# A change to a kernel

A Trainium2 kernel in Tile for eight cores. Each change is traced through the code before it is run; then its result is given, and at the end why.

## The inputs

From the reference program:

~~~python
kernel_name = 'mk_seq_postln_d1_jaxref_r8_4a5c0c'
_drawn_inputs = setup_float32
def setup_float32(seed: int=0):
    np.random.seed(seed)
    _w = jnp.asarray
    def _L0_attn_setup():
        import jax, jax.numpy as jnp
        import numpy as np
        B, T, C, NF = (8, 256, 128, 64)
        EPS = 1e-06
        def mmnorm(x):
            return x / (jnp.max(jnp.abs(x), axis=-1, keepdims=True) + EPS)
        def _scanner(y, x, freq_W, freq_b, out_W, out_b):
            z = jnp.concatenate([y, x], axis=-1)
            f = z @ freq_W + freq_b
            z = jnp.concatenate([jnp.sin(f), jnp.cos(f)], -1) @ out_W + out_b
            return mmnorm(z)
        key = jax.random.key(0)
        ks = jax.random.split(key, 8)
        def w(k, shape, fan_in):
            return jax.random.normal(k, shape, jnp.float32) * (1.0 / np.sqrt(fan_in))
        return {'x': jax.random.normal(ks[0], (B, T, C), jnp.float32), 'attn_W': w(ks[1], (C, 2 * C), C), 'attn_b': jnp.zeros((2 * C,), jnp.float32), 'freq_W': w(ks[2], (2 * C, NF), 2 * C), 'freq_b': jnp.zeros((NF,), jnp.float32), 'out_W': w(ks[3], (2 * NF, C), 2 * NF), 'out_b': jnp.zeros((C,), jnp.float32), 'proj_W': w(ks[4], (C, C), C), 'proj_b': jnp.zeros((C,), jnp.float32), 'identity': jax.random.uniform(ks[5], (C,), jnp.float32)}
    _L0_attn_in = _L0_attn_setup()
    def _L0_ffn_setup():
        import jax, jax.numpy as jnp
        import numpy as np
        TOP_K = 2
        key = jax.random.key(0)
        k1, k2, k3, k4 = jax.random.split(key, 4)
        B, S, H, I, E = (2, 256, 128, 512, 8)
        return {'hidden_states': jax.random.normal(k1, (B, S, H), jnp.float32), 'gate_w': jax.random.normal(k2, (E, H), jnp.float32) * 0.02, 'gate_up_proj': jax.random.normal(k3, (E, 2 * I, H), jnp.float32) * 0.02, 'down_proj': jax.random.normal(k4, (E, H, I), jnp.float32) * 0.02}
    _L0_ffn_in = _L0_ffn_setup()
    _d = {'L0_attn_x': _L0_attn_in['x'], 'L0_attn_attn_W': _L0_attn_in['attn_W'], 'L0_attn_attn_b': _L0_attn_in['attn_b'], 'L0_attn_freq_W': _L0_attn_in['freq_W'], 'L0_attn_freq_b': _L0_attn_in['freq_b'], 'L0_attn_out_W': _L0_attn_in['out_W'], 'L0_attn_out_b': _L0_attn_in['out_b'], 'L0_attn_proj_W': _L0_attn_in['proj_W'], 'L0_attn_proj_b': _L0_attn_in['proj_b'], 'L0_attn_identity': _L0_attn_in['identity'], 'L0_ffn_gate_w': _L0_ffn_in['gate_w'], 'L0_ffn_gate_up_proj': _L0_ffn_in['gate_up_proj'], 'L0_ffn_down_proj': _L0_ffn_in['down_proj']}
    _x0 = _d['L0_attn_x']
    _d['L0_attn_x'] = jax.random.normal(jax.random.fold_in(jax.random.key(0), 1), (8, 512, 128), dtype=_x0.dtype)
    del _x0
    return _d
def setup_float32(seed=0):
    import zlib
    import numpy as np
    out = dict(_drawn_inputs(seed))
    spreads = {'L0_attn_attn_b': (0.0, 0.1),
     'L0_attn_freq_b': (0.0, 0.1),
     'L0_attn_out_b': (0.0, 0.1),
     'L0_attn_proj_b': (0.0, 0.1)}
    factors = {'L0_ffn_gate_w': 7.786, 'L0_ffn_gate_up_proj': 6.804, 'L0_ffn_down_proj': 6.815}
    for name, (base, spread) in spreads.items():
        noise = np.random.default_rng([zlib.crc32(name.encode()), seed]).standard_normal(out[name].shape)
        drawn = base * np.exp(spread * noise) if base else spread * noise
        out[name] = jnp.asarray(drawn.astype(out[name].dtype))
    for name, factor in factors.items():
        out[name] = (out[name] * factor).astype(out[name].dtype)
    return out
def setup_inputs():
    return {k: jnp.asarray(v).astype(jnp.bfloat16) for k, v in setup_float32(0).items()}
~~~

## The kernel

This version passes the check below. Parts that the changes do not touch are left out, as marked.

~~~python
import math
from contextlib import ExitStack
import concourse.bass as bass
import concourse.tile as tile
from concourse import masks, mybir
from concourse.libnrt import (
    PhysicalAddress,
    get_dma_mask_from_physical,
    logical_to_physical_core_id,
)
A = mybir.AluOpType
F = mybir.ActivationFunctionType
DT = mybir.dt
X = mybir.AxisListType.X
INV2PI = 1.0 / (2.0 * math.pi)
TWO_PI = 6.2831845
MAGIC = 12582912.0
SHIFT = 192.0
EPS_MM = 1e-6
EPS_LN = 1e-5
C = 128
T = 512
NCH = 4
E = 8
P = 128
HINTS = {
# ... lines 27 to 118 left out
    "ve_0@act": (9, 0), "ve_1@act": (-44, 0), "ve_2@act": (30, 0), "ve_3@act": (-25, 180), "wT@pool": (28, 0),
    "wd@dve": (-32, 0), "wm_0_0@dve": (-48, -30), "wm_0_1@dve": (41, -60), "wm_1_0@dve": (12, 0),
    "wm_1_1@dve": (-12, 0), "wm_2_0@dve": (20, 0), "wm_2_1@dve": (-37, 0), "wz@dve": (-25, 0),
    "x1T_0@act": (-30, -30), "x1T_1@act": (-31, 0), "x1T_2@act": (35, 0), "x1T_3@act": (48, -90), "x1_0@dve": (31, 0),
    "x1_1@act": (19, 120), "x1_2@dve": (-22, 0), "x1_3@act": (50, 0), "xT_0@dve": (6, 120), "xT_1@dve": (12, -120),
# ... lines 124 to 134 left out
    "z_0_0": (-15, 0), "z_0_1": (51, 0), "z_0_2": (-44, 0), "z_0_3": (-39, 0), "z_8_0": (-30, 0), "z_8_1": (15, -60),
    "z_8_2": (-18, 0), "z_8_3": (-17, 0), "z_x_0": (-37, -60), "z_x_1": (3, -30), "z_x_2": (17, 0), "z_x_3": (-3, 0),
    "zb_0_0": (4, -90), "zb_0_1": (-31, 0), "zb_0_2": (-15, -30), "zb_0_3": (-15, 0), "zb_8_0": (16, -60),
    "zb_8_1": (84, 0), "zb_8_2": (-24, -120), "zb_8_3": (1, 0), "zb_x_0": (1, 0), "zb_x_2": (-1, 0),
    "zl0@dve": (30, 0), "zl_0@dve": (36, 0), "zl_1@dve": (18, 0),
}
def kind(eng, r, w, alloc, mode):
    if eng.startswith("dma") or not w:
        return None
    ty, *ix = w[0]
    if ty in ("f", "kk", "sc", "zu", "m", "me", "r", "u", "dg") and len(ix) == 2:
        k, c = ix
        if ty == "f":
            ty = "fb" if alloc else "K" if r[0][0] == "kk" else "fs" if r[0][-1] == c else "fp"
        if ty == "zu":
            ty = "zb" if alloc else "z"
        return f"{ty}_{k if mode or k in (0, 8) else 'x'}_{c}"
    return "_".join(map(str, w[0])) + ("a" if alloc else "") + "@" + eng
class Order:
    LAT = {
# ... lines 155 to 157 left out
        "pool": {"pe": 75, "dve": 72, "act": 72, "pool": 75},
    }
    def __init__(self, bufs):
        self.ops, self.bufs = [], bufs
        self.writer, self.readers = {}, {}
    def add(self, eng, occ, prio, fn, r=(), w=(), alloc=None, lag=0, post=0):
        dp, dl = HINTS.get(kind(eng, r, w, alloc, 0), (0, 0))
        prio, lag = prio + dp, max(0, lag + dl)
        o = dict(eng=eng, occ=occ, prio=prio, fn=fn, deps=set(), alloc=[alloc] if alloc else [], i=len(self.ops),
                 toks=set(r) | set(w), lag=lag, post=post, start=None)
        for t in r:
            if t in self.writer:
                o["deps"].add(self.writer[t])
        for t in w:
            if t in self.writer:
                o["deps"].add(self.writer[t])
            o["deps"].update(self.readers.get(t, ()))
        for t in r:
            self.readers.setdefault(t, []).append(o["i"])
        for t in w:
            self.writer[t] = o["i"]
            self.readers[t] = []
        o["deps"].discard(o["i"])
        self.ops.append(o)
    def end(self, d, eng):
        d = self.ops[d]
        return d["start"] + d["occ"] + self.LAT.get(d["eng"], {}).get(eng, 0) + d["post"]
    def run(self):
        users = {}
        for o in self.ops:
            for t in o["toks"]:
                users.setdefault(t, []).append(o["i"])
        held = {p: [] for p in self.bufs}
        free = {}
# ... lines 192 to 224 left out
    def issue(self):
        for o in self.order:
            o["fn"]()
def input_shard_spec():
    ax = ("core_a", "core_b", "hbm")
    return {
        "L0_attn_x": (ax, None, None),
        "L0_ffn_gate_up_proj": (ax, None, None),
        "L0_ffn_down_proj": (ax, None, None),
    }
def kernel(tc, ins, outs):
    nc = tc.nc
    f32, f16, bf16 = DT.float32, DT.float16, DT.bfloat16
    out = outs[0]
    x_d = ins["L0_attn_x"]
    PE = nc.tensor
# ... lines 241 to 248 left out
    ):
        S = Order({"A": 3, "B": 3, "C": 2, "s": 6, "hh": 6})
        t = {}
        def load(eng, key, dst, src, arrival):
            eng.dma_start(out=dst, in_=src)
            S.add("dma_" + key, arrival, 0, lambda: None, w=[("in", key)])
        x_tok = cst.tile([P, NCH, C], bf16, name="x_tok")
        xv = x_d[0].rearrange("(c p) d -> p c d", p=P)
        aW = cst.tile([P, 2 * C], bf16, name="aW")
        oW = cst.tile([P, C], bf16, name="oW")
        fW = cst.tile([P, 2, 64], bf16, name="fW")
        ab = cst.tile([P, 2], bf16, name="ab")
        zcol = cst.tile([P, 2], bf16, name="zcol")
        fbrow = cst.tile([1, 64], bf16, name="fbrow")
        gup_n = cst.tile([P, 2, 4 * C], bf16, name="gup_n")
        dn_n = cst.tile([P, 4 * P], bf16, name="dn_n")
        pW = cst.tile([P, C], bf16, name="pW")
        pbc = cst.tile([P, 1], bf16, name="pbc")
        gw = cst.tile([E, C], bf16, name="gw")
        load(nc.sync, "x0", x_tok[:, 0:2], xv[:, 0:2], 2500)
        load(nc.scalar, "aW", aW[:], ins["L0_attn_attn_W"][:, :], 2900)
        load(nc.sync, "fW", fW[:], ins["L0_attn_freq_W"][:, :].rearrange("(a p) f -> p a f", p=P), 3100)
        load(nc.scalar, "oW", oW[:], ins["L0_attn_out_W"][:, :], 3400)
        load(nc.sync, "x1", x_tok[:, 2:4], xv[:, 2:4], 3800)
        load(nc.sync, "fb", fbrow[:], ins["L0_attn_freq_b"][:].unsqueeze(0), 4300)
        load(
            nc.sync, "gup", gup_n[:],
            ins["L0_ffn_gate_up_proj"][0].rearrange("(s p j) h -> p s (j h)", s=2, p=P), 6500,
        )
        load(nc.sync, "dn", dn_n[:], ins["L0_ffn_down_proj"][0], 7500)
        load(nc.sync, "pW", pW[:], ins["L0_attn_proj_W"][:, :], 8200)
        load(nc.sync, "pb", pbc[:], ins["L0_attn_proj_b"][:].unsqueeze(1), 8800)
        load(nc.sync, "gw", gw[:], ins["L0_ffn_gate_w"][:, :], 9400)
        def psum(key, pool, shape, dtype=f32):
            p, tag = {"A": (pA, "zu"), "B": (pB, "f"), "C": (pC, "c")}[pool]
            t[key] = p.tile(shape, dtype, name="_".join(map(str, key)), tag=tag)
            return t[key]
        def sb(key, shape, dtype=f32, tag=None, pool=None):
            t[key] = (pool or fp).tile(shape, dtype, name="_".join(map(str, key)), tag=tag or str(key[0]))
            return t[key]
        MM = lambda n: n * 0.515
        id16 = cst.tile([P, P], f16, name="id16")
        idb = cst.tile([P, P], bf16, name="idb")
        nid16 = cst.tile([P, P], f16, name="nid16")
        nidb = cst.tile([P, P], bf16, name="nidb")
        jc = cst.tile([P, P], f16, name="jc")
        nhalf = cst.tile([P, 1], f32, name="nhalf")
        warm = cst.tile([P, 1], f32, name="warm")
        one0 = cst.tile([P, P], f16, name="one0")
        fones = cst.tile([P, 2 * P], f16, name="fones")
        zl = cst.tile([P, P], f16, name="zl")
        brow = cst.tile([P, 256], f16, name="brow")
        fbl = cst.tile([P, 2, 64], f16, name="fbl")
        recv = [cst.tile([P, E - 1, 2, C], bf16, name=f"recv{h}") for h in range(2)]
        wT = cst.tile([P, E, 12, P], bf16, name="wT")
        wd = cst.tile([P, 2, 2, 64], f16, name="wd")
        abf = cst.tile([P, 2], f32, name="abf")
        xT = cst.tile([P, T], bf16, name="xT")
        qT = cst.tile([P, T], f16, name="qT")
        fbf = cst.tile([1, 2, 64], f32, name="fbf")
        oWT = cst.tile([P, P], f16, name="oWT")
        rzu = cst.tile([P, 256], f16, name="rzu")
        vT = cst.tile([P, T], f32, name="vT")
        xpb = cst.tile([P, NCH, C + 1], f16, name="xpb")
        gwT = cst.tile([P, E], bf16, name="gwT")
        wmine = cst.tile([P, 12, P], bf16, name="wmine")
        V = nc.vector
        def dve(occ, fn, r=(), w=(), prio=-100, **k):
            S.add("dve", occ, prio, fn, r=r, w=w, **k)
        with tc.manual_schedule(engines={mybir.EngineType.Pool}):
            masks.make_identity(nc, id16[:])
            load(nc.gpsimd, "id", zcol[:, 1:2], ins["L0_attn_identity"][:].unsqueeze(1), 3000)
            load(nc.gpsimd, "ob", zcol[:, 0:1], ins["L0_attn_out_b"][:].unsqueeze(1), 3500)
            load(nc.gpsimd, "ab", ab[:], ins["L0_attn_attn_b"][:].rearrange("(a p) -> p a", p=P), 3900)
            for h in range(2):
                nc.gpsimd.memset(recv[h][:], 0.0)
        S.add("pool", 600, -100, lambda: None, w=[("id",)], post=100)
        S.add("pool", 4700, -100, lambda: None, r=[("id",)], w=[("recv",)])
        dve(10, lambda: V.memset(nhalf[:], -0.5), w=[("nhalf",)])
        S.add("act", 1400, -100, lambda: nc.scalar.activation(warm[:], nhalf[:], F.Silu), r=[("nhalf",)])
        dve(74, lambda: V.memset(one0[:], 0.0), w=[("o0",)])
        dve(141, lambda: V.memset(fbl[:], 0.0), w=[("fbl0",)])
        dve(141, lambda: V.memset(fbl[96:97], SHIFT), r=[("fbl0",)], w=[("fbl96",)])
        dve(74, lambda: V.memset(zl[:], 0.0), w=[("zl0",)])
        dve(141, lambda: V.memset(brow[:], 0.0), w=[("brow0",)])
        dve(141, lambda: V.memset(fones[:], 0.0), w=[("fo0",)])
        for i, (row, sl) in enumerate(((0, slice(0, 256)), (32, slice(0, 256)), (64, slice(0, P)), (96, slice(0, 256)))):
            dve(200, lambda row=row, sl=sl: V.memset(fones[row : row + 1, sl], 1.0), r=[("fo0",)], w=[("fones", i)])
        fones_r = [("fones", i) for i in range(4)]
        dve(141, lambda: V.memset(one0[0:1, :], 1.0), r=[("o0",)], w=[("one0",)])
        dve(102, lambda: V.tensor_copy(out=idb[:], in_=id16[:]), r=[("id",)], w=[("idb",)])
        dve(102, lambda: V.tensor_scalar(out=nid16[:], in0=id16[:], scalar1=-1.0, scalar2=None, op0=A.mult), r=[("id",)], w=[("nid",)])
        dve(102, lambda: V.tensor_copy(out=nidb[:], in_=nid16[:]), r=[("nid",)], w=[("nidb",)], prio=-40)
        dve(102, lambda: V.tensor_scalar(out=jc[:], in0=id16[:], scalar1=-1.0 / C, scalar2=None, op0=A.add), r=[("id",)], w=[("jc",)], prio=-30)
        dve(10, lambda: V.memset(xpb[:, :, C : C + 1], math.sqrt(EPS_LN * C)), w=[("xr1",)], prio=-30)
        dve(240, lambda: V.tensor_scalar(
            out=wd[:], in0=fW[:].unsqueeze(2).broadcast_to([P, 2, 2, 64]), scalar1=INV2PI, scalar2=None, op0=A.mult),
            r=[("in", "fW")], w=[("wd",)])
        wabf = wd[:, :, 0, :]
        dve(70, lambda: V.tensor_copy(out=zl[:, 64:65], in_=zcol[:, 1:2]), r=[("in", "id"), ("zl0",)], w=[("zl", 1)])
        dve(70, lambda: V.tensor_copy(out=zl[:, 0:1], in_=zcol[:, 0:1]), r=[("in", "ob"), ("zl0",)], w=[("zl", 0)])
        dve(70, lambda: V.tensor_copy(out=abf[:], in_=ab[:]), r=[("in", "ab")], w=[("abf",)])
        for h in range(2):
            dve(102, lambda h=h: V.tensor_scalar(
                out=fbf[:, h, :], in0=fbrow[:], scalar1=INV2PI, scalar2=0.25 * h, op0=A.mult, op1=A.add),
                r=[("in", "fb")], w=[("fbf", h)])
        dve(135, lambda: V.tensor_copy(out=fbl[0:1], in_=fbf[:]), r=[("fbf", 0), ("fbf", 1), ("fbl0",)], w=[("fblh",)])
        dve(202, lambda: V.tensor_sub(out=fbl[32:33], in0=fbf[:], in1=fbl[0:1]), r=[("fblh",)], w=[("fbll",)])
        def b_pe():
            b = psum(("b",), "A", [P, 256])
            PE.matmul(b[:, 0:C], zl[:], wabf, start=True, stop=True, skip_group_check=True)
            PE.matmul(b[:, C : 2 * C], zl[:], id16[:], start=False, stop=True, skip_group_check=True)
        S.add("pe", 220, -100, b_pe, r=[("zl", 0), ("zl", 1), ("wd",), ("id",)], w=[("b",)], alloc=("A", ("b",)))
        dve(198, lambda: V.tensor_copy(
            out=fbl[64:65], in_=t["b",][64:65, 0:64].unsqueeze(1).broadcast_to([1, 2, 64])), r=[("b",), ("fbl0",)], w=[("fbli",)])
        S.add("act", 158, -100, lambda: nc.scalar.copy(out=brow[0:1, 0:C], in_=t["b",][0:1, C : 2 * C]), r=[("b",), ("brow0",), ("fbli",)], w=[("brow", 0)])
        S.add("act", 158, -100, lambda: nc.scalar.copy(out=brow[0:1, C : 2 * C], in_=t["b",][0:1, 0:C]), r=[("b",), ("brow0",), ("fbli",)], w=[("brow", 1)])
        brow_r = [("brow", 0), ("brow", 1), ("one0",)]
        fblf = fbl[:].rearrange("p a f -> p (a f)")
        fbl_r = [("fblh",), ("fbll",), ("fbli",), ("fbl96",)] + fones_r
        def xT_pe(h):
            ps = psum(("xp_", h), "C", [P, 256], bf16)
            for c in range(2):
                PE.transpose(ps[:, c * P : (c + 1) * P], x_tok[:, h * 2 + c, :], idb[:])
        def q_pe(h):
            PE.matmul(psum(("q", h), "B", [P, 256])[:], aW[:, 0:C], xT[:, h * 256 : h * 256 + 256], start=True, stop=True)
        for h in range(2):
            hs = slice(h * 256, h * 256 + 256)
            S.add("pe", 214, -100 + h, lambda h=h: xT_pe(h), r=[("in", f"x{h}"), ("idb",)], w=[("xp_", h)], alloc=("C", ("xp_", h)))
            S.add("dve", 331, -100 + h, lambda h=h, hs=hs: V.tensor_copy(out=xT[:, hs], in_=t["xp_", h][:]), r=[("xp_", h)], w=[("xT", h)])
            S.add("pe", 213, -100 + h, lambda h=h: q_pe(h), r=[("xT", h), ("in", "aW")], w=[("q", h)], alloc=("B", ("q", h)))
            S.add("act", 358, -100 + h, lambda h=h, hs=hs: nc.scalar.activation(qT[:, hs], t["q", h][:], F.Identity, bias=abf[:, 0:1]),
                  r=[("q", h), ("abf",)], w=[("qT", h)])
        wz = cst.tile([P, P], f16, name="wz")
        dve(74, lambda: V.memset(wz[:], 0.0), w=[("wz",)], prio=-300)
        def filler(i, n, pool="C"):
            ps = psum(("fill", i), pool, [P, P])
            for _ in range(n):
                PE.matmul(ps[:], wz[:], wz[:], start=True, stop=True, skip_group_check=True)
        for i in range(17):
            S.add("pe", 214, 900 + i, lambda i=i: filler(i, 2), r=[("wz",)], w=[("fill", i)], alloc=("C", ("fill", i)))
        S.add("pe", 107, -80, lambda: PE.transpose(psum(("oWp",), "C", [P, P], bf16)[:], oW[:], idb[:]), r=[("in", "oW"), ("idb",)], w=[("oWp",)], alloc=("C", ("oWp",)))
        S.add("act", 158, -80, lambda: nc.scalar.copy(out=oWT[:], in_=t["oWp",][:]), r=[("oWp",)], w=[("oWT",)])
        dve(102, lambda: V.tensor_copy(out=rzu[:, 0:C], in_=oW[:]), r=[("in", "oW")], w=[("rzu", 0)], prio=-80)
        S.add("pe", 107, -80, lambda: PE.matmul(psum(("mp",), "C", [P, P])[:], oWT[:], wabf, start=True, stop=True), r=[("oWT",), ("wd",)], w=[("mp",)], alloc=("C", ("mp",)))
        S.add("act", 158, -80, lambda: nc.scalar.copy(out=rzu[:, C:256], in_=t["mp",][:]), r=[("mp",)], w=[("rzu", 1)])
        rzu_r = [("rzu", 0), ("rzu", 1)]
        def phys(arm, r):
            return logical_to_physical_core_id(arm.logical - arm.logical % 8 + r, arm.node_id_4, trn_type="TRN2")
# ... lines 398 to 404 left out
        def w_pe(g):
            ps = psum(("tw", g), "C", [P, 4, P], bf16 if g < 2 else f32)
            for j in range(4):
                if g < 2:
                    PE.transpose(ps[:, j, :], gup_n[:, g, j * C : (j + 1) * C], idb[:])
                else:
                    PE.matmul(
                        ps[:, j, :], dn_n[:].rearrange("p (i j) -> p j i", j=4)[:, j, :], jc[:],
                        start=(j == 0), stop=True, skip_group_check=True,
                    )
        def w_act(g, h):
            V.tensor_copy(
                out=wmine[:, g * 4 + 2 * h : g * 4 + 2 * h + 2].rearrange("p j i -> p (j i)"),
                in_=t["tw", g][:, 2 * h : 2 * h + 2].rearrange("p j i -> p (j i)"),
            )
# ... lines 420 to 439 left out
        def v_pe(h):
            v_ps = psum(("v_ps", h), "C", [P, 256])
            PE.matmul(v_ps[:], aW[:, C : 2 * C], xT[:, h * 256 : h * 256 + 256], start=True, stop=True)
        def x_pe(h):
            xp = psum(("xp", h), "C", [P, 2, C])
            for c in range(2):
                PE.matmul(xp[:, c], xT[:, (2 * h + c) * P : (2 * h + c + 1) * P], jc[:], start=(c == 0), stop=False, skip_group_check=True)
                PE.matmul(xp[:, c], pbm[:], jc[:], start=False, stop=True, skip_group_check=True)
        pbm = cst.tile([P, P], f16, name="pbm")
        pbf = cst.tile([P, 1], f32, name="pbf")
        pWT = cst.tile([P, C], f16, name="pWT")
        pWc = cst.tile([P, C], f16, name="pWc")
        def pbm_dve():
            nc.vector.tensor_copy(out=pbf[:], in_=pbc[:])
            nc.vector.tensor_scalar(out=pbm[:], in0=id16[:], scalar1=0.0, scalar2=pbf[:], op0=A.mult, op1=A.add)
        def p1_pe():
            PE.transpose(psum(("p1",), "C", [P, C], bf16)[:], pW[:], idb[:])
        def p2_pe():
            PE.matmul(psum(("p2",), "C", [P, C])[:], pWT[:], jc[:], start=True, stop=True)
        def g_pe():
            PE.transpose(psum(("gwp",), "C", [P, E], bf16)[:], gw[:], idb[0:E, 0:E])
# ... lines 461 to 476 left out
        wa2 = wd[:, 0].rearrange("p h f -> p (h f)")
        wb2 = wd[:, 1].rearrange("p h f -> p (h f)")
# ... lines 479 to 481 left out
        rot = lambda k, i: t["dg", k, i]
        def f_bias(k, c, n):
            f = psum(("f", k, c), "B", [P, P])
            w = min(n, P)
            rhs = fones[:, P - w : 2 * P - w] if c * P < n else fones[:, P : 2 * P]
            PE.matmul(f[:], fblf, rhs, start=True, stop=False, skip_group_check=True)
        def f_mm(k, c, lo, hi, lhsT, rhs):
            PE.matmul(t["f", k, c][:, lo:hi], lhsT(), rhs(), start=False, stop=False, skip_group_check=True)
        def f_sub(k, c):
            neg = nid16 if k == 0 else nidb
            PE.matmul(t["f", k, c][:], neg[:], t["kk", k, c][:], start=False, stop=True, skip_group_check=True)
        def round_f(k, c):
            if k == 0:
                kk = sb(("kk", k, c), [P, P], f16, f"kf{c}", stp)
                nc.vector.tensor_scalar(
                    out=kk[:], in0=t["f", k, c][:], scalar1=MAGIC, scalar2=MAGIC, op0=A.add, op1=A.subtract
                )
            else:
                nc.scalar.copy(out=sb(("kk", k, c), [P, P], bf16, f"kk{c}", stp)[:], in_=t["f", k, c][:])
        def a_sin(k, c):
            sc = sb(("sc", k, c), [P, P], f16, f"sc{c}", stp)
            nc.scalar.activation(sc[:], t["f", k, c][:], F.Sin, scale=TWO_PI)
        def z_bias(k, c, w):
            zu = psum(("zu", k, c), "A", [P, 256])
            PE.matmul(zu[:, 0:w], one0[:], brow[:, 0:w], start=True, stop=False, skip_group_check=True)
        def z_mm(k, c, w):
            PE.matmul(t["zu", k, c][:, 0:w], t["sc", k, c][:], rzu[:, 0:w], start=False, stop=True, skip_group_check=True)
        def d_max(k, c):
            m = sb(("m", k, c), [P, 1], f32, f"m{c}", stp)
            nc.vector.tensor_reduce(
                out=m[:], in_=t["zu", k, c][:, 0:C], axis=X, op=A.max, apply_absolute_value=True
            )
        def d_me(k, c):
            me = sb(("me", k, c), [P, 1], f32, f"me{c}", stp)
            nc.vector.tensor_scalar(out=me[:], in0=t["m", k, c][:], scalar1=EPS_MM, scalar2=None, op0=A.add)
        def d_r(k, c):
            nc.vector.reciprocal(sb(("r", k, c), [P, 1], f32, f"r{c}", stp)[:], t["me", k, c][:])
        def a_u(k, c):
            u = sb(("u", k, c), [P, 2, 2, 64], f16, f"u{c}", stp)
            uin = t["zu", k, c][:, C:256].rearrange("p (a f) -> p a f", a=2).unsqueeze(2).broadcast_to([P, 2, 2, 64])
            nc.scalar.copy(out=u[:], in_=uin)
        def d_dg(k, c):
            dg = sb(("dg", k, c), [P, P], f16, f"dg{c}", stp)
            nc.vector.tensor_scalar(out=dg[:], in0=id16[:], scalar1=t["r", k, c][:], scalar2=None, op0=A.mult)
        O = dict(fb=14, fm=-5, kk=-24, K=-6, sin=8, zb=-25, z=0, max=20, me=29, r=1, u=-13, dg=-24)
        G = dict(fb=0, zb=100, max=60, u=150, dg=30)
        for k, n in enumerate(steps):
            last = k == len(steps) - 1
            for c in range(NCH):
                pr = 3 * k + c
                f = ("f", k, c)
                S.add("pe", 66, pr + O["fb"], lambda k=k, c=c, n=n: f_bias(k, c, n), r=fbl_r, w=[f], alloc=("B", f), lag=G["fb"])
                mms = []
                cs = lambda i: slice(i * P, (i + 1) * P)
                if k == 0:
                    lo = 1 if c == 0 else 0
                    mms.append((0, P, lambda: wb2, lambda c=c: qT[:, cs(c)], [("qT", c // 2), ("wd",)]))
                    mms.append((lo, P, lambda: wa2, lambda c=c, lo=lo: qT[:, c * P + lo - 1 : c * P + P - 1], [("qT", c // 2), ("qT", max(c - 1, 0) // 2), ("wd",)]))
                else:
                    j = k - 1
                    src = lambda i: [("u", j, i), ("dg", j, i)]
                    if n < P:
                        if c > 0:
                            mms.append((0, n, lambda j=j, c=c: ua(j, c - 1), lambda j=j, c=c, n=n: rot(j, c - 1)[:, P - n : P], src(c - 1)))
                        mms.append((n, P, lambda j=j, c=c: ua(j, c), lambda j=j, c=c, n=n: rot(j, c)[:, 0 : P - n], src(c)))
                    elif c >= n // P:
                        i = c - n // P
                        mms.append((0, P, lambda j=j, i=i: ua(j, i), lambda j=j, i=i: rot(j, i)[:], src(i)))
                    mms.append((0, P, lambda j=j, c=c: ub(j, c), lambda j=j, c=c: rot(j, c)[:], src(c)))
                for lo, hi, l, r_, rd in mms:
                    S.add("pe", MM(hi - lo), pr + O["fm"], lambda k=k, c=c, a=(lo, hi, l, r_): f_mm(k, c, *a), r=rd, w=[f])
                if k == 0:
                    S.add("dve", 198, pr + O["kk"], lambda k=k, c=c: round_f(k, c), r=[f], w=[("kk", k, c)])
                else:
                    S.add("act", 158, pr + O["kk"], lambda k=k, c=c: round_f(k, c), r=[f], w=[("kk", k, c)])
                S.add("pe", 66, pr + O["K"], lambda k=k, c=c: f_sub(k, c), r=[("kk", k, c), ("nid",), ("nidb",)], w=[f])
                S.add("act", 158, pr + O["sin"], lambda k=k, c=c: a_sin(k, c), r=[f], w=[("sc", k, c)])
                w = C if last else 256
                zu = ("zu", k, c)
                S.add("pe", MM(w), pr + O["zb"], lambda k=k, c=c, w=w: z_bias(k, c, w), r=brow_r + ([("kk", k, c)] if last else []), w=[zu], alloc=("A", zu), lag=0 if last else G["zb"])
                S.add("pe", MM(w), pr + O["z"], lambda k=k, c=c, w=w: z_mm(k, c, w), r=[("sc", k, c)] + rzu_r, w=[zu])
                S.add("dve", 198, pr + O["max"], lambda k=k, c=c: d_max(k, c), r=[zu], w=[("m", k, c)], lag=G["max"])
                S.add("dve", 69, pr + O["me"], lambda k=k, c=c: d_me(k, c), r=[("m", k, c)], w=[("me", k, c)])
                if not last:
                    S.add("dve", 75, pr + O["r"], lambda k=k, c=c: d_r(k, c), r=[("me", k, c)], w=[("r", k, c)])
                    S.add("act", 264, pr + O["u"], lambda k=k, c=c: a_u(k, c), r=[zu, ("m", k, c)], w=[("u", k, c)], lag=G["u"])
                    S.add("dve", 163, pr + O["dg"], lambda k=k, c=c: d_dg(k, c), r=[("r", k, c)], w=[("dg", k, c)], lag=G["dg"])
        L = len(steps) - 1
        x1T = cst.tile([P, T], f16, name="x1T")
        def a_sq(key, src):
            v = sb(("ve",) + key, [P, 1], f32, "ve")
            j = sb(("jk",) + key, [P, C + 1], bf16, "jk")
            nc.scalar.activation(j[:], src, F.Square, scale=1.0 / math.sqrt(C), accum_out=v[:])
        def g_pow(key):
            nc.gpsimd.tensor_tensor(sb(("rs",) + key, [P, 1], f32, "rs")[:], t[("ve",) + key][:], nhalf[:], A.pow)
        def d_scale(key, dst, src):
            nc.vector.tensor_scalar(out=dst, in0=src, scalar1=t[("rs",) + key][:], scalar2=None, op0=A.mult)
        def zT_bias(c):
            PE.matmul(psum(("zT", c), "C", [P, P])[:], brow[:, 0:C], one0[:], start=True, stop=False)
        def zT_mm(c):
            PE.matmul(t["zT", c][:], rzu[:, 0:C], t["sc", L, c][:], start=False, stop=True)
        def d_y(c):
            nc.vector.tensor_tensor(
                out=sb(("yT", c), [P, P], f16)[:], in0=t["zT", c][:], in1=vT[:, c * P : (c + 1) * P], op=A.mult
            )
        def h_mm(c):
            h = psum(("h", c), "B", [P, C + 1])
            PE.matmul(h[:], t["dgm", c][:], xpb[:, c], start=True, stop=False, skip_group_check=True)
            PE.matmul(h[:, 0:C], t["yT", c][:], pWc[:], start=False, stop=True, skip_group_check=True)
        def d_dgm(c):
            nc.vector.tensor_scalar(
                out=sb(("dgm", c), [P, P], f16)[:], in0=id16[:], scalar1=t["me", L, c][:], scalar2=None, op0=A.mult)
        def x_T(c):
            PE.transpose(psum(("xt", c), "A", [P, P], f16)[:], t["x1", c][:], id16[:])
# ... lines 596 to 616 left out
        def l_mm(h, b):
            tv = x1T[:, h * 256 : h * 256 + 256].rearrange("k (p b) -> k b p", b=2)[:, b, :]
            lx = psum(("lx", h, b), "C", [P, E + C])
            PE.matmul(lx[:, 0:E], tv, gwT[:], start=True, stop=True, skip_group_check=True)
            PE.matmul(lx[:, E : E + C], tv, jc[:], start=False, stop=True, skip_group_check=True)
        def d_m8(h, b):
            m8 = sb(("m8", h, b), [P, 8])
            nc.vector.max(out=m8[:], in_=lxs[h, b][:, 0:E])
        def d_ns(h, b):
            m8 = t["m8", h, b]
            nc.vector.tensor_scalar(
                out=sb(("ns", h, b), [P, 1])[:], in0=m8[:, 0:1], scalar1=m8[:, 1:2], scalar2=-0.5, op0=A.add, op1=A.mult
            )
        def a_th(h, b):
            nc.scalar.activation(sb(("th", h, b), [P, E])[:], lxs[h, b][:, 0:E], F.Tanh, bias=t["ns", h, b][:])
        def a_lx(h, b):
            w = lxs[h, b] = cst.tile([P, E + C + 1], f32, name=f"lxs{h}{b}")
            nc.scalar.copy(out=w[:, 0 : E + C], in_=t["lx", h, b][:])
            accs[h, b] = w[:, E : E + C]
            nc.gpsimd.memset(w[:, E + C : E + C + 1], math.sqrt(EPS_LN * C))
        def d_sg(h, b):
            nc.vector.tensor_scalar(out=sb(("sg", h, b), [P, E])[:], in0=t["th", h, b][:], scalar1=0.5, scalar2=0.5, op0=A.mult, op1=A.add)
        def d_ce(h, b):
            ces[h, b] = cst.tile([P, E], f32, name=f"ce{h}{b}")
            nc.vector.scalar_tensor_tensor(
                out=ces[h, b][:], in0=lxs[h, b][:, 0:E], scalar=t["m8", h, b][:, 1:2], in1=t["sg", h, b][:], op0=A.is_ge, op1=A.mult
            )
# ... lines 644 to 654 left out
        HT = T // 2
        def up_mm(h, e, jj, s):
            tk = slice(h * HT, (h + 1) * HT)
            ps = psum(("gu"[s], h, e, jj), "AB"[s], [P, 2, HT])
            for j2 in range(2):
                PE.matmul(ps[:, j2, :], wT[:, e, s * 4 + jj * 2 + j2, :], x1T[:, tk], start=(j2 == 0), stop=True, skip_group_check=True)
        def a_silu(h, e, jj):
            nc.scalar.activation(sb(("s", h, e, jj), [P, 2, HT], bf16)[:], t["g", h, e, jj][:], F.Silu)
        def d_hh(h, e, jj):
            nc.vector.tensor_tensor(
                out=sb(("hh", h, e, jj), [P, 2, HT], bf16)[:], in0=t["u", h, e, jj][:], in1=t["s", h, e, jj][:], op=A.mult
            )
        def down(h, e, jj):
            if jj == 0:
                psum(("y", h, e), "C", [P, 2, C])
            y, hh = t["y", h, e], t["hh", h, e, jj]
            for j2 in range(2):
                for b in range(2):
                    PE.matmul(
                        y[:, b], hh[:, j2].rearrange("k (p b) -> k b p", b=2)[:, b, :],
                        wT[:, e, 8 + jj * 2 + j2, :],
                        start=(jj == 0 and j2 == 0 and b == 0), stop=(jj == 1 and j2 == 1), skip_group_check=True,
                    )
        def d_acc(h, e, b):
            acc, ce = accs[h, b], ces[h, b]
            nc.vector.scalar_tensor_tensor(
                out=acc[:], in0=t["y", h, e][:, b], scalar=ce[:, e : e + 1], in1=acc, op0=A.mult, op1=A.add
            )
        def a_t(h, e, b):
            nc.scalar.activation(sb(("t", h, e, b), [P, C])[:], t["y", h, e][:, b], F.Copy, scale=ces[h, b][:, e : e + 1])
        def g_acc(h, e, b):
            nc.gpsimd.tensor_tensor(accs[h, b], accs[h, b], t["t", h, e, b][:], A.add)
        o_sb = [cst.tile([P, 2, C], bf16, name=f"o_sb{h}") for h in range(2)]
        def send(h):
            for arm in tc.SwitchCoreId([mybir.EngineType.Pool], n=256):
# ... lines 690 to 692 left out
                if rank == 0:
# ... lines 694 to 696 left out
                    cc.wait_inc(hsem[h], total, acquire=[recv[h][:]])
                else:
                    cc.remote_dma(
                        recv[h][:, rank - 1], o_sb[h][:], remote_sem=hsem[h], pid=pa.pnc, routing_id=pa.rid,
                        dma_engine_mask=get_dma_mask_from_physical(int(arm) % 128, root),
                    )
            ov = out[:, h * HT : (h + 1) * HT, :].rearrange("r (p b) d -> p r b d", b=2)
            nc.sync.dma_start(out=ov[:, 0], in_=o_sb[h][:])
            nc.sync.dma_start(out=ov[:, 1:8], in_=recv[h][:])
        ve2 = [cst.tile([P, 2], f32, name=f"ve2{h}") for h in range(2)]
        rs2 = [cst.tile([P, 2], f32, name=f"rs2{h}") for h in range(2)]
        nhalf2 = cst.tile([P, 2], f32, name="nhalf2")
        dve(10, lambda: V.memset(nhalf2[:], -0.5), w=[("nhalf2",)], prio=-30)
        def a_sq2(h, b):
            j = sb(("jk", "b", h, b), [P, C + 1], bf16, "jk")
            nc.scalar.activation(j[:], lxs[h, b][:, E:], F.Square, scale=1.0 / math.sqrt(C), accum_out=ve2[h][:, b : b + 1])
        def g_pow2(h):
            nc.gpsimd.tensor_tensor(rs2[h][:], ve2[h][:], nhalf2[:], A.pow)
        for h in range(2):
            for e in range(E):
                for jj in range(2):
                    pr = 200 + (h * E + e) * 10 + jj * 4
                    xr_ = [("x1T", 2 * h), ("x1T", 2 * h + 1), ("wT",)]
                    for s in range(2):
                        S.add("pe", 264, pr, lambda a=(h, e, jj, s): up_mm(*a), r=xr_, w=[("gu"[s], h, e, jj)], alloc=("AB"[s], ("gu"[s], h, e, jj)))
                    S.add("act", 478, pr, lambda a=(h, e, jj): a_silu(*a), r=[("g", h, e, jj)], w=[("s", h, e, jj)], alloc=("s", ("s", h, e, jj)))
                    S.add("dve", 602, pr, lambda a=(h, e, jj): d_hh(*a), r=[("u", h, e, jj), ("s", h, e, jj)], w=[("hh", h, e, jj)], alloc=("hh", ("hh", h, e, jj)))
                    y = ("y", h, e)
                    S.add("pe", 264, pr, lambda a=(h, e, jj): down(*a), r=[("hh", h, e, jj)], w=[y], alloc=("C", y) if jj == 0 else None)
                for b in range(2):
                    acc, ce = ("acc", h, b), ("ce", h, b)
                    if (b == 0 and e % 2 == 0) or e == E - 1:
                        S.add("dve", 263, pr, lambda a=(h, e, b): d_acc(*a), r=[y, ce], w=[acc])
                    else:
                        S.add("act", 251, pr, lambda a=(h, e, b): a_t(*a), r=[y, ce], w=[("t", h, e, b)])
                        S.add("pool", 409, pr, lambda a=(h, e, b): g_acc(*a), r=[("t", h, e, b)], w=[acc])
# ... lines 733 to 735 left out
            S.add("pool", 505, pr, lambda h=h: g_pow2(h), r=[("ve2", h, 0), ("ve2", h, 1), ("nhalf2",)], w=[("rs2", h)])
            S.add("dve", 196, pr, lambda h=h: nc.vector.tensor_scalar(out=o_sb[h][:, 0], in0=accs[h, 0], scalar1=rs2[h][:, 0:1], scalar2=None, op0=A.mult), r=[("rs2", h), ("acc", h, 0)], w=[("o", h, 0)])
            S.add("act", 251, pr, lambda h=h: nc.scalar.activation(o_sb[h][:, 1], accs[h, 1], F.Copy, scale=rs2[h][:, 1:2]), r=[("rs2", h), ("acc", h, 1)], w=[("o", h, 1)])
            S.add("pool", 400, pr, lambda h=h: send(h), r=[("o", h, 0), ("o", h, 1)])
# ... lines 740 to 743 left out
~~~

## The check

Each version is built for the chip and then run in the instruction-level simulator with its race detector on. The run must end, and the outputs must be finite and agree with the reference within bounds. A version can fail by a data race, a semaphore race, a deadlock, NaN or inf, wrong values, a read of memory that it has not written, or a refusal by the build. The simulator fills memory that was never written with NaN and refuses most reads of bytes that still belong to an earlier tile. Tile gives a tile its slot at its first write; tiles of one tag take their slots in the order in which the code first writes them, while other ready work may be reordered; a deadlock over slots is found when the kernel is built.

## Change 1, to the kernel above

~~~diff
--- before.py
+++ after.py
@@ -138,6 +138,8 @@
     "zb_8_1": (84, 0), "zb_8_2": (-24, -120), "zb_8_3": (1, 0), "zb_x_0": (1, 0), "zb_x_2": (-1, 0),
     "zl0@dve": (30, 0), "zl_0@dve": (36, 0), "zl_1@dve": (18, 0),
 }
+STEP_HINTS = {
+}
 def kind(eng, r, w, alloc, mode):
     if eng.startswith("dma") or not w:
         return None
@@ -161,8 +163,9 @@
         self.ops, self.bufs = [], bufs
         self.writer, self.readers = {}, {}
     def add(self, eng, occ, prio, fn, r=(), w=(), alloc=None, lag=0, post=0):
-        dp, dl = HINTS.get(kind(eng, r, w, alloc, 0), (0, 0))
-        prio, lag = prio + dp, max(0, lag + dl)
+        for hints in (HINTS, STEP_HINTS):
+            dp, dl = hints.get(kind(eng, r, w, alloc, hints is STEP_HINTS), (0, 0))
+            prio, lag = prio + dp, max(0, lag + dl)
         o = dict(eng=eng, occ=occ, prio=prio, fn=fn, deps=set(), alloc=[alloc] if alloc else [], i=len(self.ops),
                  toks=set(r) | set(w), lag=lag, post=post, start=None)
         for t in r:
@@ -266,19 +269,19 @@
         pbc = cst.tile([P, 1], bf16, name="pbc")
         gw = cst.tile([E, C], bf16, name="gw")
         load(nc.sync, "x0", x_tok[:, 0:2], xv[:, 0:2], 2500)
-        load(nc.scalar, "aW", aW[:], ins["L0_attn_attn_W"][:, :], 2900)
+        load(nc.scalar, "aW", aW[:], ins["L0_attn_attn_W"][:, :], 2800)
         load(nc.sync, "fW", fW[:], ins["L0_attn_freq_W"][:, :].rearrange("(a p) f -> p a f", p=P), 3100)
-        load(nc.scalar, "oW", oW[:], ins["L0_attn_out_W"][:, :], 3400)
-        load(nc.sync, "x1", x_tok[:, 2:4], xv[:, 2:4], 3800)
-        load(nc.sync, "fb", fbrow[:], ins["L0_attn_freq_b"][:].unsqueeze(0), 4300)
+        load(nc.sync, "fb", fbrow[:], ins["L0_attn_freq_b"][:].unsqueeze(0), 3500)
+        load(nc.sync, "oW", oW[:], ins["L0_attn_out_W"][:, :], 3900)
+        load(nc.sync, "x1", x_tok[:, 2:4], xv[:, 2:4], 4400)
         load(
             nc.sync, "gup", gup_n[:],
-            ins["L0_ffn_gate_up_proj"][0].rearrange("(s p j) h -> p s (j h)", s=2, p=P), 6500,
+            ins["L0_ffn_gate_up_proj"][0].rearrange("(s p j) h -> p s (j h)", s=2, p=P), 6300,
         )
-        load(nc.sync, "dn", dn_n[:], ins["L0_ffn_down_proj"][0], 7500)
-        load(nc.sync, "pW", pW[:], ins["L0_attn_proj_W"][:, :], 8200)
-        load(nc.sync, "pb", pbc[:], ins["L0_attn_proj_b"][:].unsqueeze(1), 8800)
-        load(nc.sync, "gw", gw[:], ins["L0_ffn_gate_w"][:, :], 9400)
+        load(nc.sync, "dn", dn_n[:], ins["L0_ffn_down_proj"][0], 7100)
+        load(nc.sync, "pW", pW[:], ins["L0_attn_proj_W"][:, :], 7500)
+        load(nc.sync, "pb", pbc[:], ins["L0_attn_proj_b"][:].unsqueeze(1), 7900)
+        load(nc.sync, "gw", gw[:], ins["L0_ffn_gate_w"][:, :], 8300)
         def psum(key, pool, shape, dtype=f32):
             p, tag = {"A": (pA, "zu"), "B": (pB, "f"), "C": (pC, "c")}[pool]
             t[key] = p.tile(shape, dtype, name="_".join(map(str, key)), tag=tag)
@@ -296,7 +299,7 @@
         warm = cst.tile([P, 1], f32, name="warm")
         one0 = cst.tile([P, P], f16, name="one0")
         fones = cst.tile([P, 2 * P], f16, name="fones")
-        zl = cst.tile([P, P], f16, name="zl")
+        zl = [cst.tile([P, P], f16, name=f"zl{i}") for i in range(2)]
         brow = cst.tile([P, 256], f16, name="brow")
         fbl = cst.tile([P, 2, 64], f16, name="fbl")
         recv = [cst.tile([P, E - 1, 2, C], bf16, name=f"recv{h}") for h in range(2)]
@@ -304,8 +307,9 @@
         wd = cst.tile([P, 2, 2, 64], f16, name="wd")
         abf = cst.tile([P, 2], f32, name="abf")
         xT = cst.tile([P, T], bf16, name="xT")
-        qT = cst.tile([P, T], f16, name="qT")
-        fbf = cst.tile([1, 2, 64], f32, name="fbf")
+        aqT = cst.tile([P, P], bf16, name="aqT")
+        mW = [cst.tile([P, P], f16, name=f"mW{a}") for a in range(2)]
+        bqb = cst.tile([P, P], f16, name="bqb")
         oWT = cst.tile([P, P], f16, name="oWT")
         rzu = cst.tile([P, 256], f16, name="rzu")
         vT = cst.tile([P, T], f32, name="vT")
@@ -318,8 +322,8 @@
         with tc.manual_schedule(engines={mybir.EngineType.Pool}):
             masks.make_identity(nc, id16[:])
             load(nc.gpsimd, "id", zcol[:, 1:2], ins["L0_attn_identity"][:].unsqueeze(1), 3000)
-            load(nc.gpsimd, "ob", zcol[:, 0:1], ins["L0_attn_out_b"][:].unsqueeze(1), 3500)
-            load(nc.gpsimd, "ab", ab[:], ins["L0_attn_attn_b"][:].rearrange("(a p) -> p a", p=P), 3900)
+            load(nc.gpsimd, "ab", ab[:], ins["L0_attn_attn_b"][:].rearrange("(a p) -> p a", p=P), 3600)
+            load(nc.gpsimd, "ob", zcol[:, 0:1], ins["L0_attn_out_b"][:].unsqueeze(1), 4200)
             for h in range(2):
                 nc.gpsimd.memset(recv[h][:], 0.0)
         S.add("pool", 600, -100, lambda: None, w=[("id",)], post=100)
@@ -328,8 +332,10 @@
         S.add("act", 1400, -100, lambda: nc.scalar.activation(warm[:], nhalf[:], F.Silu), r=[("nhalf",)])
         dve(74, lambda: V.memset(one0[:], 0.0), w=[("o0",)])
         dve(141, lambda: V.memset(fbl[:], 0.0), w=[("fbl0",)])
-        dve(141, lambda: V.memset(fbl[96:97], SHIFT), r=[("fbl0",)], w=[("fbl96",)])
-        dve(74, lambda: V.memset(zl[:], 0.0), w=[("zl0",)])
+        for h in range(2):
+            dve(110, lambda h=h: V.memset(fbl[96:97, h], SHIFT + 0.25 * h), r=[("fbl0",)], w=[("fbl96", h)])
+        for i in range(2):
+            dve(74, lambda i=i: V.memset(zl[i][:], 0.0), w=[("zl0", i)])
         dve(141, lambda: V.memset(brow[:], 0.0), w=[("brow0",)])
         dve(141, lambda: V.memset(fones[:], 0.0), w=[("fo0",)])
         for i, (row, sl) in enumerate(((0, slice(0, 256)), (32, slice(0, 256)), (64, slice(0, P)), (96, slice(0, 256)))):
@@ -341,46 +347,52 @@
         dve(102, lambda: V.tensor_copy(out=nidb[:], in_=nid16[:]), r=[("nid",)], w=[("nidb",)], prio=-40)
         dve(102, lambda: V.tensor_scalar(out=jc[:], in0=id16[:], scalar1=-1.0 / C, scalar2=None, op0=A.add), r=[("id",)], w=[("jc",)], prio=-30)
         dve(10, lambda: V.memset(xpb[:, :, C : C + 1], math.sqrt(EPS_LN * C)), w=[("xr1",)], prio=-30)
+        wz = cst.tile([P, P], f16, name="wz")
+        dve(74, lambda: V.memset(wz[:], 0.0), w=[("wz",)], prio=-300)
         dve(240, lambda: V.tensor_scalar(
             out=wd[:], in0=fW[:].unsqueeze(2).broadcast_to([P, 2, 2, 64]), scalar1=INV2PI, scalar2=None, op0=A.mult),
             r=[("in", "fW")], w=[("wd",)])
         wabf = wd[:, :, 0, :]
-        dve(70, lambda: V.tensor_copy(out=zl[:, 64:65], in_=zcol[:, 1:2]), r=[("in", "id"), ("zl0",)], w=[("zl", 1)])
-        dve(70, lambda: V.tensor_copy(out=zl[:, 0:1], in_=zcol[:, 0:1]), r=[("in", "ob"), ("zl0",)], w=[("zl", 0)])
+        dve(70, lambda: V.tensor_copy(out=zl[0][:, 64:65], in_=zcol[:, 1:2]), r=[("in", "id"), ("zl0", 0)], w=[("zl", 0)])
+        dve(70, lambda: V.tensor_copy(out=zl[1][:, 0:1], in_=zcol[:, 0:1]), r=[("in", "ob"), ("zl0", 1)], w=[("zl", 1)])
         dve(70, lambda: V.tensor_copy(out=abf[:], in_=ab[:]), r=[("in", "ab")], w=[("abf",)])
-        for h in range(2):
-            dve(102, lambda h=h: V.tensor_scalar(
-                out=fbf[:, h, :], in0=fbrow[:], scalar1=INV2PI, scalar2=0.25 * h, op0=A.mult, op1=A.add),
-                r=[("in", "fb")], w=[("fbf", h)])
-        dve(135, lambda: V.tensor_copy(out=fbl[0:1], in_=fbf[:]), r=[("fbf", 0), ("fbf", 1), ("fbl0",)], w=[("fblh",)])
-        dve(202, lambda: V.tensor_sub(out=fbl[32:33], in0=fbf[:], in1=fbl[0:1]), r=[("fblh",)], w=[("fbll",)])
+        dve(163, lambda: V.tensor_scalar(out=bqb[:], in0=wz[:], scalar1=abf[:, 0:1], scalar2=None, op0=A.add), r=[("abf",), ("wz",)], w=[("bqb",)])
+        fbd = fbrow[:].unsqueeze(1).broadcast_to([1, 2, 64])
+        dve(135, lambda: V.tensor_scalar(out=fbl[0:1], in0=fbd, scalar1=INV2PI, scalar2=None, op0=A.mult), r=[("in", "fb"), ("fbl0",)], w=[("fblh",)])
+        dve(202, lambda: V.scalar_tensor_tensor(out=fbl[32:33], in0=fbd, scalar=INV2PI, in1=fbl[0:1], op0=A.mult, op1=A.subtract), r=[("fblh",)], w=[("fbll",)])
+        def bi_pe():
+            PE.matmul(psum(("bi",), "A", [P, C])[:], zl[0][:], wabf, start=True, stop=True)
         def b_pe():
             b = psum(("b",), "A", [P, 256])
-            PE.matmul(b[:, 0:C], zl[:], wabf, start=True, stop=True, skip_group_check=True)
-            PE.matmul(b[:, C : 2 * C], zl[:], id16[:], start=False, stop=True, skip_group_check=True)
-        S.add("pe", 220, -100, b_pe, r=[("zl", 0), ("zl", 1), ("wd",), ("id",)], w=[("b",)], alloc=("A", ("b",)))
+            PE.matmul(b[:, 0:C], zl[1][:], wabf, start=True, stop=True, skip_group_check=True)
+            PE.matmul(b[:, C : 2 * C], zl[1][:], id16[:], start=False, stop=True, skip_group_check=True)
+        S.add("pe", 107, -100, bi_pe, r=[("zl", 0), ("wd",)], w=[("bi",)], alloc=("A", ("bi",)))
         dve(198, lambda: V.tensor_copy(
-            out=fbl[64:65], in_=t["b",][64:65, 0:64].unsqueeze(1).broadcast_to([1, 2, 64])), r=[("b",), ("fbl0",)], w=[("fbli",)])
-        S.add("act", 158, -100, lambda: nc.scalar.copy(out=brow[0:1, 0:C], in_=t["b",][0:1, C : 2 * C]), r=[("b",), ("brow0",), ("fbli",)], w=[("brow", 0)])
-        S.add("act", 158, -100, lambda: nc.scalar.copy(out=brow[0:1, C : 2 * C], in_=t["b",][0:1, 0:C]), r=[("b",), ("brow0",), ("fbli",)], w=[("brow", 1)])
+            out=fbl[64:65], in_=t["bi",][64:65, 0:64].unsqueeze(1).broadcast_to([1, 2, 64])), r=[("bi",), ("fbl0",)], w=[("fbli",)])
+        S.add("pe", 220, -90, b_pe, r=[("zl", 1), ("wd",), ("id",)], w=[("b",)], alloc=("A", ("b",)))
+        S.add("act", 158, -90, lambda: nc.scalar.copy(out=brow[0:1, 0:C], in_=t["b",][0:1, C : 2 * C]), r=[("b",), ("brow0",)], w=[("brow", 0)])
+        S.add("act", 158, -90, lambda: nc.scalar.copy(out=brow[0:1, C : 2 * C], in_=t["b",][0:1, 0:C]), r=[("b",), ("brow0",)], w=[("brow", 1)])
         brow_r = [("brow", 0), ("brow", 1), ("one0",)]
         fblf = fbl[:].rearrange("p a f -> p (a f)")
-        fbl_r = [("fblh",), ("fbll",), ("fbli",), ("fbl96",)] + fones_r
+        fbl_r = [("fblh",), ("fbll",), ("fbli",), ("fbl96", 0), ("fbl96", 1)] + fones_r
         def xT_pe(h):
             ps = psum(("xp_", h), "C", [P, 256], bf16)
             for c in range(2):
                 PE.transpose(ps[:, c * P : (c + 1) * P], x_tok[:, h * 2 + c, :], idb[:])
-        def q_pe(h):
-            PE.matmul(psum(("q", h), "B", [P, 256])[:], aW[:, 0:C], xT[:, h * 256 : h * 256 + 256], start=True, stop=True)
+        def aq_pe():
+            PE.transpose(psum(("aqp",), "B", [P, P], bf16)[:], aW[:, 0:C], idb[:])
+        def m_pe(a):
+            PE.matmul(psum(("mWp", a), "B", [P, P])[:], aqT[:], wd[:, a].rearrange("p h f -> p (h f)"), start=True, stop=True)
+        S.add("pe", 107, -100, aq_pe, r=[("in", "aW"), ("idb",)], w=[("aqp",)], alloc=("B", ("aqp",)))
+        S.add("dve", 198, -100, lambda: V.tensor_copy(out=aqT[:], in_=t["aqp",][:]), r=[("aqp",)], w=[("aqT",)])
+        for a in (1, 0):
+            S.add("pe", 107, -100, lambda a=a: m_pe(a), r=[("aqT",), ("wd",)], w=[("mWp", a), ("mWg", a)], alloc=("B", ("mWp", a)))
+        S.add("dve", 198, -100, lambda: V.tensor_copy(out=mW[1][:], in_=t["mWp", 1][:]), r=[("mWp", 1)], w=[("mW", 1)])
+        S.add("act", 158, -100, lambda: nc.scalar.copy(out=mW[0][:], in_=t["mWp", 0][:]), r=[("mWp", 0)], w=[("mW", 0)])
         for h in range(2):
             hs = slice(h * 256, h * 256 + 256)
             S.add("pe", 214, -100 + h, lambda h=h: xT_pe(h), r=[("in", f"x{h}"), ("idb",)], w=[("xp_", h)], alloc=("C", ("xp_", h)))
             S.add("dve", 331, -100 + h, lambda h=h, hs=hs: V.tensor_copy(out=xT[:, hs], in_=t["xp_", h][:]), r=[("xp_", h)], w=[("xT", h)])
-            S.add("pe", 213, -100 + h, lambda h=h: q_pe(h), r=[("xT", h), ("in", "aW")], w=[("q", h)], alloc=("B", ("q", h)))
-            S.add("act", 358, -100 + h, lambda h=h, hs=hs: nc.scalar.activation(qT[:, hs], t["q", h][:], F.Identity, bias=abf[:, 0:1]),
-                  r=[("q", h), ("abf",)], w=[("qT", h)])
-        wz = cst.tile([P, P], f16, name="wz")
-        dve(74, lambda: V.memset(wz[:], 0.0), w=[("wz",)], prio=-300)
         def filler(i, n, pool="C"):
             ps = psum(("fill", i), pool, [P, P])
             for _ in range(n):
@@ -530,13 +542,16 @@
             for c in range(NCH):
                 pr = 3 * k + c
                 f = ("f", k, c)
-                S.add("pe", 66, pr + O["fb"], lambda k=k, c=c, n=n: f_bias(k, c, n), r=fbl_r, w=[f], alloc=("B", f), lag=G["fb"])
+                S.add("pe", 66, pr + O["fb"], lambda k=k, c=c, n=n: f_bias(k, c, n), r=fbl_r + ([("mWg", 0), ("mWg", 1)] if k == 0 else [("kk", 0, c)] if k == 1 else []), w=[f], alloc=("B", f), lag=G["fb"])
                 mms = []
                 cs = lambda i: slice(i * P, (i + 1) * P)
                 if k == 0:
                     lo = 1 if c == 0 else 0
-                    mms.append((0, P, lambda: wb2, lambda c=c: qT[:, cs(c)], [("qT", c // 2), ("wd",)]))
-                    mms.append((lo, P, lambda: wa2, lambda c=c, lo=lo: qT[:, c * P + lo - 1 : c * P + P - 1], [("qT", c // 2), ("qT", max(c - 1, 0) // 2), ("wd",)]))
+                    xs = [("xT", c // 2), ("xT", max(c - 1, 0) // 2)]
+                    mms.append((0, P, lambda: mW[1][:], lambda c=c: xT[:, cs(c)], [("xT", c // 2), ("mW", 1)]))
+                    mms.append((lo, P, lambda: mW[0][:], lambda c=c, lo=lo: xT[:, c * P + lo - 1 : c * P + P - 1], xs + [("mW", 0)]))
+                    mms.append((0, P, lambda: wb2, lambda: bqb[:], [("bqb",), ("wd",)]))
+                    mms.append((lo, P, lambda: wa2, lambda lo=lo: bqb[:, lo:], [("bqb",), ("wd",)]))
                 else:
                     j = k - 1
                     src = lambda i: [("u", j, i), ("dg", j, i)]
@@ -549,7 +564,7 @@
                         mms.append((0, P, lambda j=j, i=i: ua(j, i), lambda j=j, i=i: rot(j, i)[:], src(i)))
                     mms.append((0, P, lambda j=j, c=c: ub(j, c), lambda j=j, c=c: rot(j, c)[:], src(c)))
                 for lo, hi, l, r_, rd in mms:
-                    S.add("pe", MM(hi - lo), pr + O["fm"], lambda k=k, c=c, a=(lo, hi, l, r_): f_mm(k, c, *a), r=rd, w=[f])
+                    S.add("pe", MM(hi - lo) if k else 60, pr + O["fm"], lambda k=k, c=c, a=(lo, hi, l, r_): f_mm(k, c, *a), r=rd, w=[f])
                 if k == 0:
                     S.add("dve", 198, pr + O["kk"], lambda k=k, c=c: round_f(k, c), r=[f], w=[("kk", k, c)])
                 else:
@@ -722,7 +737,7 @@
                     S.add("act", 478, pr, lambda a=(h, e, jj): a_silu(*a), r=[("g", h, e, jj)], w=[("s", h, e, jj)], alloc=("s", ("s", h, e, jj)))
                     S.add("dve", 602, pr, lambda a=(h, e, jj): d_hh(*a), r=[("u", h, e, jj), ("s", h, e, jj)], w=[("hh", h, e, jj)], alloc=("hh", ("hh", h, e, jj)))
                     y = ("y", h, e)
-                    S.add("pe", 264, pr, lambda a=(h, e, jj): down(*a), r=[("hh", h, e, jj)], w=[y], alloc=("C", y) if jj == 0 else None)
+                    S.add("pe", 264, pr, lambda a=(h, e, jj): down(*a), r=[("hh", h, e, jj), ("yo", h, e - 1)], w=[y, ("yo", h, e)], alloc=("C", y) if jj == 0 else None)
                 for b in range(2):
                     acc, ce = ("acc", h, b), ("ce", h, b)
                     if (b == 0 and e % 2 == 0) or e == E - 1:
~~~

### Trace

1. Hunks in order.
 - An empty `STEP_HINTS`; `add` loops over both hint tables.
 - Loads reordered: `fb` earlier, `oW` moved to the sync queue, arrival estimates changed; on Pool, `ab` before `ob`.
 - `zl` becomes two f16 tiles. `qT` and `fbf` go; `aqT`, `mW[0..1]`, `bqb` arrive.
 - `fbl` row 96 gets `SHIFT + 0.25 * h`; rows 0 and 32 are built straight from `fbrow`.
 - New PSUM tile `bi` (pool A); `b` is now separate and later, and the `brow` copies drop `("fbli",)`.
 - `q_pe` and its activation go; `aq_pe` and `m_pe` use pool B. `wz` moves up.
 - At k=0 `f_bias` gains the `mWg` tokens, at k=1 `("kk", 0, c)`. The k=0 matmuls become four.
 - `down` gains a `("yo", h, e)` chain.

2. Hints. With mode False, `kind` behaves as before. With mode True the key is looked up in an empty dict, giving (0, 0), so the second pass only repeats `max(0, lag)`. An op with no `w` gives None, absent from both tables. Keys such as `zl0_0@dve` merely miss their old hint. Only priorities and lags move.

3. Loads. Each tile, or part of one, is still loaded once, and every reader names an `("in", key)` token whose load is traced earlier, or follows an op that does. Arrival numbers feed only the Python model; the real waits come from the tile accesses. `zcol` columns 0 and 1 are written by separate DMAs and read by separate copies. A wrong estimate changes the order and costs time, but does not change the values.

4. Is the algebra of the folded query right? Before: q = aWq.T x + ab, then f += wb2.T q(t) + wa2.T q(t-1). Now `aq_pe` transposes `aW[:, 0:C]`, so `aqT[j, i]` = aW[i, j]. `m_pe` has `aqT` stationary (K=j, M=i) and `wd[:, a]` moving (K=j, N=(h f)=128), so `mWp[i, f]` = sum over j of aW[i, j] wd[j, f]. Then `mW[1]` stationary with `xT[:, cs(c)]` gives wb2.T aWq.T x. The bias is `bqb`, every column equal to `abf[:, 0:1]`, multiplied by `wb2` and `wa2`. The two forms are equal.

5. Shift indices. c=0: lo=1, `xT[:, 0:127]` into f columns 1:128, 127 wide, and `bqb[:, 1:]` is also 127 wide; column 0 gets neither, as its y is the identity. c=2: lo=0, `xT[:, 255:383]`, 128 wide, straddling the halves; `xs` holds `("xT", 1)` and `("xT", 0)`. c=3: `xT[:, 383:511]`. Lambda defaults bind `c` and `lo`. All widths agree.

6. Does the cosine quarter turn survive? Row 96 of `fbl` now holds 192.0 and 192.25 in f16. Spacing between 128 and 256 is 0.125, so both are exact. `fones` row 96 is one over all 256 columns, so each f column gets the shift once. The quarter left `fbf`, so it is not counted twice. For k>0 the bf16 copy near 192 has spacing 1 and rounds to whole turns, as before.

7. The frequency bias. Row 0 is f16(fb·INV2PI); row 32 is `(fbd * INV2PI) - fbl[0:1]`, the residual. The in0 is `fbrow` on partition 0 broadcast to [1, 2, 64], in1 is `fbl[0:1]` also on partition 0, and the output is partition 32. The Trainium skill's VectorE page warns of two SBUF inputs starting in different quadrants; both start in quadrant 0, so that hang clause has no instruction to attach to. `("fblh",)` orders row 0 first. The memset of `fbl` precedes both.

8. `bi` and `b`. `zl[0]` column 64 is the identity vector, hence `bi[64, 0:64]` = id·wa, copied to `fbl` row 64. `zl[1]` column 0 is out_b, hence `b[0, 0:C]` = ob·wabf and `b[0, C:2C]` = ob. The first matmul into `b` starts the bank; the second has start=False on disjoint columns, whose bits were cleared by the first, so it overwrites. By the Trainium skill's PSUM page, that is the permitted idiom for two groups sharing a bank. Zeros fill the other `zl` columns through the `zl0` tokens. The dropped `("fbli",)` read kept a reader order on the old shared `b`; `bi` now has its own bank. Nothing is read unwritten.

9. Operands. `mW` f16 with `xT` bf16 mixes two 16-bit types; `x_pe` already multiplies bf16 `xT` by f16 `jc`. The transpose of bf16 `aW` writes a bf16 PSUM tile with even, unit-step rows, as the Trainium skill requires for each element to land at its own address. `bqb` takes one fp32 [P, 1] scalar and `wz`, which is zeroed first through `("wz",)`. VectorE and ScalarE each read one PSUM input. Every row is at most 128 f32, inside a bank. No illegal operand appears.

10. Can pool B, three slots, lock up? The danger: three f(0, c) hold all slots, waiting for `mW`, while `mWp` waits for a slot. The f_bias at k=0 reads `("mWg", 0)` and `("mWg", 1)`, written by `m_pe`, so both `mWp` tiles are first written before any f(0, c). `aqp` comes before them by `("aqT",)`. Their releases are the `mW` copies, which need nothing from f. That closes it.

11. k=1: f(1, c) may take a slot before f(0, 3). It needs u and dg of (0, c) and perhaps (0, c-1), never (0, 3) while c<3; and f(0, c) itself was allocated before `kk(0, c)`. f(1, 3) follows kk(0, 3). Pool A: `bi` is freed by the `fbli` copy, `b` by the two `brow` copies; every `z_bias` reads `brow`, so zu cannot crowd out `b`. The `u`, `dg` and `sc` tags in `stp` are reused once per k; their buffer count is in a left-out line, and the dependency structure for k≥1 is unchanged.

12. Does the `yo` chain form a cycle? Both `down(h, e, jj)` write `("yo", h, e)` and read `("yo", h, e-1)`. For e=0 there is no writer of `("yo", h, -1)`, so no edge. e=1 waits for the two downs of e=0; e=7 for e=6. `Order.add` links an op only to ops added earlier, and the downs are added in rising e, so the edges point backwards only. `w[0]` stays `y`, so the hint key is unaffected.

13. Removed names. The printed uses of `qT`, `fbf`, `("q", h)` and bare `zl` are all replaced. Some middle sections and the body of `run` are left out and are not judged. Space: `qT` drops 1024 bytes a partition and the new tiles add about 1280; growth is small.

14. Precision. `mW` rounded to f16 has relative error 2^-11; formerly `qT` was rounded to f16 at the same relative size, with x exact in bf16. The phase error stays of that order.

15. Weighing: no fault was found. The riskiest new access is pool B shared by `aqp`, `mWp` and f(0, c), closed by the `mWg` reads in `f_bias`. The leftover risk is a slot order arising from the shifted schedule inside the left-out `run`. The forecast is a pass.

Verdict before the run: it passes the check (chance of passing: 83 in 100).

### Result

The version passed the check.

## Why change 1 passed

A near version read memory that it had not written, or went out of bounds:

~~~text
concourse.bass_interp.WorkerFailure: Worker process crashed during simulation: 1 (exit code 1), 2 (exit code 1), 3 (exit code 1), 4 (exit code 1), 5 (exit code 1), 6 (exit code 1), 7 (exit code 1), 8 (exit code 1)
Worker 1 raised RuntimeError: Attempt to read data for sbuf tensor wz_176 (id: 47) accessed memory that's uninitialized
(The other workers' errors are in this exception's `raised`, and on stderr.)
~~~

From that version to this one (the hunks that bear on the fault; 3 others are left out):

~~~diff
--- before.py
+++ after.py
@@ -348,4 +348,6 @@
         dve(102, lambda: V.tensor_scalar(out=jc[:], in0=id16[:], scalar1=-1.0 / C, scalar2=None, op0=A.add), r=[("id",)], w=[("jc",)], prio=-30)
         dve(10, lambda: V.memset(xpb[:, :, C : C + 1], math.sqrt(EPS_LN * C)), w=[("xr1",)], prio=-30)
+        wz = cst.tile([P, P], f16, name="wz")
+        dve(74, lambda: V.memset(wz[:], 0.0), w=[("wz",)], prio=-300)
         dve(240, lambda: V.tensor_scalar(
             out=wd[:], in0=fW[:].unsqueeze(2).broadcast_to([P, 2, 2, 64]), scalar1=INV2PI, scalar2=None, op0=A.mult),
@@ -392,6 +394,4 @@
             S.add("pe", 214, -100 + h, lambda h=h: xT_pe(h), r=[("in", f"x{h}"), ("idb",)], w=[("xp_", h)], alloc=("C", ("xp_", h)))
             S.add("dve", 331, -100 + h, lambda h=h, hs=hs: V.tensor_copy(out=xT[:, hs], in_=t["xp_", h][:]), r=[("xp_", h)], w=[("xT", h)])
-        wz = cst.tile([P, P], f16, name="wz")
-        dve(74, lambda: V.memset(wz[:], 0.0), w=[("wz",)], prio=-300)
         def filler(i, n, pool="C"):
             ps = psum(("fill", i), pool, [P, P])
~~~

The easiest place to break was the new bias tile: `bqb` is built with `in0=wz[:]`. The rule comes from the code. In `Order.add` a read gains a dependency only `if t in self.writer`, meaning the writer was added earlier. A write added later instead takes every earlier reader as a dependency, through `o["deps"].update(self.readers.get(t, ()))`.

Here `wz = cst.tile(...)` and its memset, with `w=[("wz",)]`, are added before the `bqb` operation, which reads `("wz",)`. So the memset comes first, and `bqb` is zero plus `abf[:, 0:1]`.

In the near version the same two lines stood after the `xT` loop. `bqb` then found no writer, and the memset was made to depend on `bqb`. The order was therefore reversed for certain, and `prio=-300` could not undo it. The lambda looks `wz` up only when it is issued, so the late name raised no Python error. The message names `sbuf tensor wz_176` as uninitialized, which fits exactly.

In the kernel before the change, the late position was harmless: the printed reader, `filler`, is added after the memset.

On a chip. No chip run of this version is shown, and a pass in the simulator leaves that open.

The trace in hindsight. Step 9 decided it with "zeroed first through `("wz",)`", but it did not check that the memset is added before the read, which is what makes the token work.

Step 9's "Every row is at most 128 f32" is false: `b` is `[P, 256]` f32, 1024 bytes, still inside a 2 KiB bank. Step 13's "growth is small" is false: 1280 bytes are added, while `qT` (1024) and `fbf` (512) go, a net fall of 256.

Step 11 protects `b` but not `bi`: `z_bias` reads `brow`, which no longer waits for `("fbli",)`, so before the last k no token keeps `zu` tiles behind `bi`. The pass settles that only for this schedule. Step 11's "the dependency structure for k≥1 is unchanged" is false: at k=1 `f_bias` gains a read of `("kk", 0, c)`, as steps 1 and 11 themselves note. Step 10's "That closes it" holds by tokens only for f(0, c), and for f(1, c) through `kk`: for k≥2 `f_bias` reads `fbl_r` alone, so no printed token keeps those tiles behind `mWp` in pool B, and the pass settles that too only for this schedule. Steps 11 and 13 leave the hidden `run` and buffer counts open.

To carry over. When a hand-written dependency recorder links a read only to writers already added, check for each new reader of an existing tile that the initialising write is added earlier in the code; a matching token and an early priority do not suffice.
